# Setup of a two-layer graph kernel with hand-placed semaphores: constant rows, weight products and the step pipeline behind them

A Trainium2 kernel in raw Bass, reviewed for correctness before it was run.

## The reference

~~~python
import numpy as np
import jax
import jax.numpy as jnp
def _softmax(x, axis=-1):
    return jax.nn.softmax(x, axis=axis)
def _gelu(x):
    return jax.nn.gelu(x, approximate=True)
def _silu(x):
    return jax.nn.silu(x)
def _sigmoid(x):
    return jax.nn.sigmoid(x)
def _layernorm(x, axis=-1, eps=1e-05):
    m = jnp.mean(x, axis=axis, keepdims=True)
    v = jnp.var(x, axis=axis, keepdims=True)
    return (x - m) / jnp.sqrt(v + eps)
def _scatter_add(tgt, idx, src, axis=0):
    return tgt.at[idx].add(src)
def _segment_sum(src, seg, n):
    return jax.ops.segment_sum(src, seg, n)
kernel_name = 'mk_adj_resnorm_d2_adj_r2_9e1e99'
def setup_inputs(seed: int=0):
    np.random.seed(seed)
    _w = jnp.asarray
    def _rec_inputs():
        import jax
        import jax.numpy as jnp
        _gk = jax.random.key(seed)
        x = -0.0002928 + 1 * jax.random.normal(jax.random.fold_in(_gk, 1), (64, 128, 256), jnp.float32)
        _a = jax.random.bernoulli(jax.random.fold_in(_gk, 2), 0.0625, (64, 128, 128))
        _a = jnp.logical_or(_a, jnp.swapaxes(_a, -1, -2))
        _a = jnp.logical_or(_a, jnp.eye(128, dtype=bool))
        _af = _a.astype(jnp.float32)
        _af = _af * jax.random.uniform(jax.random.fold_in(_gk, 3), (64, 128, 128), jnp.float32, 0.05, 1)
        adj = _af
        return (x, adj)
    x, adj = _rec_inputs()
    def _L0_gnn_setup():
        import jax, jax.numpy as jnp
        import numpy as np
        B, N, DIN, DOUT, K = (4, 1024, 256, 256, 3)
        key = jax.random.key(seed)
        ks = jax.random.split(key, 8)
        X = jax.random.normal(ks[0], (B, N, DIN), dtype=jnp.float32)
        A = jax.random.uniform(ks[1], (B, N, N), dtype=jnp.float32)
        Wv = jax.random.normal(ks[2], (DIN, DOUT), dtype=jnp.float32) * 0.02
        bv = jax.random.normal(ks[3], (DOUT,), dtype=jnp.float32) * 0.02
        aw = jax.random.normal(ks[4], (2 * DOUT, 1), dtype=jnp.float32) * 0.05
        ab = jax.random.normal(ks[5], (1,), dtype=jnp.float32) * 0.05
        Wk = jax.random.normal(ks[6], (K, DIN, DOUT), dtype=jnp.float32) * 0.02
        bk = jax.random.normal(ks[7], (K, DOUT), dtype=jnp.float32) * 0.02
        return {'X': X, 'A': A, 'Wv': Wv, 'bv': bv, 'aw': aw, 'ab': ab, 'Wk': Wk, 'bk': bk}
    _L0_gnn_all = _L0_gnn_setup()
    _L0_gnn_in = {k: v for k, v in _L0_gnn_all.items() if k in ('Wv', 'bv', 'aw', 'ab', 'Wk', 'bk')}
    del _L0_gnn_all
    def _L1_gnn_setup():
        import jax, jax.numpy as jnp
        import numpy as np
        B, N, D = (8, 1024, 256)
        key = jax.random.key(seed)
        ks = jax.random.split(key, 8)
        scale = 0.5 / np.sqrt(D)
        x = jax.random.normal(ks[0], (B, N, D), dtype=jnp.float32)
        adj = jax.random.uniform(ks[1], (B, N, N), dtype=jnp.float32)
        Wq_w = jax.random.normal(ks[2], (D, D), dtype=jnp.float32) * scale
        Wk_w = jax.random.normal(ks[3], (D, D), dtype=jnp.float32) * scale
        Wv_w = jax.random.normal(ks[4], (D, D), dtype=jnp.float32) * scale
        Wq_b = jnp.zeros((D,), dtype=jnp.float32)
        Wk_b = jnp.zeros((D,), dtype=jnp.float32)
        Wv_b = jnp.zeros((D,), dtype=jnp.float32)
        return {'x': x, 'adj': adj, 'Wq_w': Wq_w, 'Wq_b': Wq_b, 'Wk_w': Wk_w, 'Wk_b': Wk_b, 'Wv_w': Wv_w, 'Wv_b': Wv_b}
    _L1_gnn_all = _L1_gnn_setup()
    _L1_gnn_in = {k: v for k, v in _L1_gnn_all.items() if k in ('Wq_w', 'Wq_b', 'Wk_w', 'Wk_b', 'Wv_w', 'Wv_b')}
    del _L1_gnn_all
    return {'x': x, 'adj': adj, 'L0_gnn_Wv': _L0_gnn_in['Wv'], 'L0_gnn_bv': _L0_gnn_in['bv'], 'L0_gnn_aw': _L0_gnn_in['aw'], 'L0_gnn_ab': _L0_gnn_in['ab'], 'L0_gnn_Wk': _L0_gnn_in['Wk'], 'L0_gnn_bk': _L0_gnn_in['bk'], 'L1_gnn_Wq_w': _L1_gnn_in['Wq_w'], 'L1_gnn_Wq_b': _L1_gnn_in['Wq_b'], 'L1_gnn_Wk_w': _L1_gnn_in['Wk_w'], 'L1_gnn_Wk_b': _L1_gnn_in['Wk_b'], 'L1_gnn_Wv_w': _L1_gnn_in['Wv_w'], 'L1_gnn_Wv_b': _L1_gnn_in['Wv_b']}
def reference(x, adj, L0_gnn_Wv, L0_gnn_bv, L0_gnn_aw, L0_gnn_ab, L0_gnn_Wk, L0_gnn_bk, L1_gnn_Wq_w, L1_gnn_Wq_b, L1_gnn_Wk_w, L1_gnn_Wk_b, L1_gnn_Wv_w, L1_gnn_Wv_b):
    import jax
    import jax.numpy as jnp
    def _L0_gnn_ref(X, A, Wv, bv, aw, ab, Wk, bk):
        import jax, jax.numpy as jnp
        import numpy as np
        B, N, DIN, DOUT, K = (4, 1024, 256, 256, 3)
        d = Wv.shape[1]
        Xw = X @ Wv + bv
        sj = Xw @ aw[:d, 0]
        si = Xw @ aw[d:, 0]
        e = jax.nn.leaky_relu(sj[:, None, :] + si[:, :, None] + ab[0], negative_slope=0.2)
        alpha_matrix = A * jnp.exp(e)
        transition = alpha_matrix / (jnp.sum(alpha_matrix, axis=-1, keepdims=True) + 1e-12)
        H = jnp.zeros(X.shape[:-1] + (d,), dtype=X.dtype)
        Xk = X
        for k in range(Wk.shape[0]):
            H = H + Xk @ Wk[k] + bk[k]
            Xk = jnp.einsum('bij,bjd->bid', transition, Xk)
        return jax.nn.relu(H)
    def _L1_gnn_ref(x, adj, Wq_w, Wq_b, Wk_w, Wk_b, Wv_w, Wv_b):
        import jax, jax.numpy as jnp
        import numpy as np
        B, N, D = (8, 1024, 256)
        query = jnp.einsum('bnd,od->bno', x, Wq_w) + Wq_b
        keyt = jnp.einsum('bnd,od->bno', x, Wk_w) + Wk_b
        value = jnp.einsum('bnd,od->bno', x, Wv_w) + Wv_b
        weight = jnp.einsum('bqd,bkd->bqk', query, keyt)
        weight = adj * jnp.exp(weight)
        weight = weight / jnp.sum(weight, axis=2, keepdims=True)
        return jnp.einsum('bqk,bkd->bqd', weight, value)
    x = _layernorm(x + _L0_gnn_ref(x, adj, L0_gnn_Wv, L0_gnn_bv, L0_gnn_aw, L0_gnn_ab, L0_gnn_Wk, L0_gnn_bk), axis=-1)
    x = _layernorm(x + _L1_gnn_ref(x, adj, L1_gnn_Wq_w, L1_gnn_Wq_b, L1_gnn_Wk_w, L1_gnn_Wk_b, L1_gnn_Wv_w, L1_gnn_Wv_b), axis=-1)
    return x
_drawn_inputs = setup_inputs
def setup_inputs(seed=0):
    import zlib
    import numpy as np
    out = dict(_drawn_inputs(seed))
    spreads = {'L1_gnn_Wq_b': (0.0, 0.1), 'L1_gnn_Wk_b': (0.0, 0.8), 'L1_gnn_Wv_b': (0.0, 0.1)}
    factors = {'L0_gnn_Wv': 3.628, 'L0_gnn_bv': 8.0, 'L0_gnn_aw': 3.695}
    for name, (base, spread) in spreads.items():
        noise = np.random.default_rng([zlib.crc32(name.encode()), seed]).standard_normal(out[name].shape)
        drawn = base * np.exp(spread * noise) if base else spread * noise
        out[name] = jnp.asarray(drawn.astype(out[name].dtype))
    for name, factor in factors.items():
        out[name] = (out[name] * factor).astype(out[name].dtype)
    return out
~~~

## The kernel before

This version failed with a data race:

~~~text
RaceCondition: Serialization hazard (Pool instruction with Q7 core 2 writing SBUF partitions 32-47 then Pool instruction with Q7 core 0 writing SBUF partitions 32-47): the earlier instruction is Pool instruction #11 and engine Pool is only synchronized with Pool instructions through #6 when the current instruction issues; two Q7 cores both reading, or both writing, the same 16 SBUF partitions at the same time can corrupt data and hang the Pool engine (seen on trn2 hardware). Make the Pool engine wait for the earlier instruction's completion before it issues the current one.
Earlier instruction:
I-217 :  PL TensorScalarAffineSelect out=[dt.float32@ident_set:[[128, 128], [1, 128]]] in=[R[Pool_val_1065353216_218], dt.float32@ident_set:[[128, 128], [1, 128]]] base=0 pattern=[[-1, 128]] channel_multiplier=1 compare_op=AluOpType.not_equal fill_value=nan  update:S[ident_set]++1
Current instruction:
I-222 :  PL Memset out=[dt.float32@adds_raw_set+16640:[[512, 1], [1, 256]]] mode=Const constant=730643660  update:S[adds_set]++1
~~~

~~~python
from contextlib import ExitStack
import concourse.bass as bass
from concourse import mybir
F32 = mybir.dt.float32
F32R = mybir.dt.float32r
BF16 = mybir.dt.bfloat16
ALU = mybir.AluOpType
ACT = mybir.ActivationFunctionType
B, N, D = 64, 128, 256
PG = 2
PAIRS = B // PG
C = D // 128
SLOPE = 0.2
ROW_EPS = 1e-12
LN_EPS = 1e-5
UNROLL = 4
LAGS = 4
W_COLS = 3 * D + 4
Z_COLS = D + 4
V_COLS = D + 2
VS_COLS = V_COLS + N
class Pair:
    def __init__(self, base, shift):
        self.base, self.shift = base, shift
    def exists(self):
        return not isinstance(self.base, int) or 0 <= self.base + self.shift < PAIRS
    def slot(self, ring):
        return (self.base + self.shift if isinstance(self.base, int) else self.shift) % ring
    def index(self):
        return self.base + self.shift
    def count(self, per_pair, extra):
        if isinstance(self.base, int):
            return per_pair * (self.base + self.shift) + extra
        return self.base * per_pair + (per_pair * self.shift + extra)
    def turns(self, ring, extra):
        whole = 16 * (self.shift // ring + extra) if not isinstance(self.base, int) else None
        if whole is None:
            return 16 * ((self.base + self.shift) // ring + extra)
        return self.base * (16 // ring) + whole
    def has(self, before):
        return not isinstance(self.base, int) or self.base + self.shift - before >= 0
def run_steps(engine, step):
    for p in range(UNROLL):
        step([Pair(0, p - lag) for lag in range(LAGS + 1)])
    with engine.Fori(UNROLL, PAIRS, UNROLL) as i:
        for k in range(UNROLL):
            step([Pair(i, k - lag) for lag in range(LAGS + 1)])
    for p in range(PAIRS, PAIRS + LAGS):
        step([Pair(0, p - lag) for lag in range(LAGS + 1)])
def wait(engine, sem, value):
    if not isinstance(value, int) or value > 0:
        engine.wait_ge(sem, value)
def two_layer_graph_kernel(nc, x, xt, adjt, columns, Wv0t, ab, Wk0, bk0, Wq1, Wk1, Wv1t, bv1, out):
    with ExitStack() as ctx:
        def sb(name, shape, dt=F32):
            return ctx.enter_context(nc.sbuf_tensor(name, shape, dt))
        def psum(name, shape):
            return ctx.enter_context(nc.psum_tensor(name, shape, F32))
        def sem(name):
            return ctx.enter_context(nc.semaphore(name))
        w_raw = sb("w_raw", [128, C, W_COLS])
        w_hi, w_lo = (sb(n, [128, C, W_COLS], F32R) for n in ("w_hi", "w_lo"))
        wv0t_raw = sb("wv0t_raw", [128, C, D])
        wq1_raw = sb("wq1_raw", [128, C, D])
        wk1_raw = sb("wk1_raw", [128, C, D])
        v_raw = sb("v_raw", [128, C, V_COLS])
        m_hi, m_lo = (sb(n, [128, C, D], F32R) for n in ("m_hi", "m_lo"))
        cols = sb("cols", [128, C, 5])
        ab_all = sb("ab_all", [128, 1])
        s_const = sb("s_const", [128, 4])
        u_col = sb("u_col", [128, C])
        c_const = sb("c_const", [128, 1])
        bv_all = sb("bv_all", [128, D])
        adds_raw = sb("adds_raw", [128, 2, D])
        adds_rest = sb("adds_rest", [128, 2, D])
        adds_hi, adds_mid, adds_low, adds = (
            sb(n, [128, 2, D], BF16) for n in ("adds_hi", "adds_mid", "adds_low", "adds"))
        ones_bf = sb("ones_bf", [128, 128], BF16)
        ones = sb("ones", [128, 128])
        ident = sb("ident", [128, 128])
        minus_half = sb("minus_half", [128, PG])
        xt_in = sb("xt_in", [128, 4, C, PG, N])
        x_in = sb("x_in", [128, 4, PG, D])
        adjt_in = sb("adjt_in", [128, 4, PG, N])
        y_out = sb("y_out", [128, 2, PG, D])
        xt_hi, xt_lo = (sb(n, [128, 2, C, PG, N], F32R) for n in ("xt_hi", "xt_lo"))
        s_cols = sb("s_cols", [128, PG, 4])
        z_hi, z_lo = (sb(n, [128, 2, PG, D], F32R) for n in ("z_hi", "z_lo"))
        e_full, e_slope, e_max, alpha, row_inv, t_all = (
            sb(n, [128, PG, N]) for n in ("e_full", "e_slope", "e_max", "alpha", "row_inv", "t_all"))
        t_hi, t_lo = (sb(n, [128, PG, N], F32R) for n in ("t_hi", "t_lo"))
        u_hi, u_lo = (sb(n, [128, PG, D], F32R) for n in ("u_hi", "u_lo"))
        y1 = sb("y1", [128, PG, D])
        stats1 = sb("stats1", [128, PG, 6])
        mean_var1 = sb("mean_var1", [128, PG, 2])
        var_eps1 = sb("var_eps1", [128, PG])
        rstd1 = sb("rstd1", [128, PG])
        x1 = sb("x1", [128, PG, D])
        x1t_hi, x1t_lo = (sb(n, [128, C, PG, N], F32R) for n in ("x1t_hi", "x1t_lo"))
        gv_hi, gv_lo = (sb(n, [128, PG, C, VS_COLS], F32R) for n in ("gv_hi", "gv_lo"))
        x1_bv = sb("x1_bv", [128, 2, PG, D])
        e_score, w_all = (sb(n, [128, PG, N]) for n in ("e_score", "w_all"))
        wt_hi, wt_lo = (sb(n, [128, PG, N], F32R) for n in ("wt_hi", "wt_lo"))
        v_hi, v_lo = (sb(n, [128, PG, V_COLS], F32R) for n in ("v_hi", "v_lo"))
        e_c, den, den_inv, o_scale = (sb(n, [128, PG]) for n in ("e_c", "den", "den_inv", "o_scale"))
        y2 = sb("y2", [128, PG, D])
        stats2 = sb("stats2", [128, PG, 6])
        mean_var2 = sb("mean_var2", [128, PG, 2])
        var_eps2 = sb("var_eps2", [128, PG])
        rstd2 = sb("rstd2", [128, PG])
        hu = psum("hu", [128, 2, PG, 2 * D])
        zs = psum("zs", [128, 2 * D])
        xg = psum("xg", [128, C, PG, N])
        vo = psum("vo", [128, PG, 2 * D])
        s_spread = zs[:, 0:PG * N].rearrange("p (g n) -> p g n", g=PG)
        row_sum = s_spread
        ld_w, ld_cols, ld_m, ld_v, ld_adds = (
            sem(n) for n in ("ld_w", "ld_cols", "ld_m", "ld_v", "ld_adds"))
        consts_set, adds_zero, adds_set, ident_set = (
            sem(n) for n in ("consts_set", "adds_zero", "adds_set", "ident_set"))
        setup_mm, setup_cols, setup_hi, setup_lo, adds_split = (
            sem(n) for n in ("setup_mm", "setup_cols", "setup_hi", "setup_lo", "adds_split"))
        xt_loaded = [sem(f"xt_loaded{n}") for n in range(4)]
        x_loaded = [sem(f"x_loaded{n}") for n in range(4)]
        adjt_loaded = [sem(f"adjt_loaded{n}") for n in range(4)]
        stored = [sem(f"stored{n}") for n in range(2)]
        xt_hi_set, xt_lo_set = sem("xt_hi_set"), sem("xt_lo_set")
        z_mm, xw_mm = sem("z_mm"), sem("xw_mm")
        z_hi_set, z_lo_set = sem("z_hi_set"), sem("z_lo_set")
        s_spread_mm, e_set, e_max_set, alpha_set = (
            sem(n) for n in ("s_spread_mm", "e_set", "e_max_set", "alpha_set"))
        row_sum_mm, row_inv_set, t_set, t_hi_set, t_lo_set = (
            sem(n) for n in ("row_sum_mm", "row_inv_set", "t_set", "t_hi_set", "t_lo_set"))
        u_mm, u_hi_set, u_lo_set, h_mm = (sem(n) for n in ("u_mm", "u_hi_set", "u_lo_set", "h_mm"))
        y1_set, stats1_set, mean1_set, var1_set, rstd1_set, x1_set = (
            sem(n) for n in ("y1_set", "stats1_set", "mean1_set", "var1_set", "rstd1_set", "x1_set"))
        x1t_mm, x1t_hi_set, x1t_lo_set = (sem(n) for n in ("x1t_mm", "x1t_hi_set", "x1t_lo_set"))
        g_mm, g_hi_set, g_lo_set, x1_bv_set = (
            sem(n) for n in ("g_mm", "g_hi_set", "g_lo_set", "x1_bv_set"))
        vs_mm, vs_read, v_lo_set, w_set, wt_hi_set, wt_lo_set = (
            sem(n) for n in ("vs_mm", "vs_read", "v_lo_set", "w_set", "wt_hi_set", "wt_lo_set"))
        o_mm, den_set, den_inv_set, o_scale_set, y2_set = (
            sem(n) for n in ("o_mm", "den_set", "den_inv_set", "o_scale_set", "y2_set"))
        stats2_set, mean2_set, var2_set, rstd2_set, y_out_set = (
            sem(n) for n in ("stats2_set", "mean2_set", "var2_set", "rstd2_set", "y_out_set"))
        by_chunk = "(c p) n -> p c n"
        block = ctx.enter_context(nc.Block())
        @block.sync
        def _(sp):
            def load(q):
                if q.has(4):
                    sp.wait_ge(xt_lo_set, q.count(1, -3))
                sp.dma_start(xt_in[:, q.slot(4)], xt[q.index()]).then_inc(xt_loaded[q.slot(4)], 16)
                if q.has(4):
                    sp.wait_ge(y1_set, q.count(1, -3))
                sp.dma_start(x_in[:, q.slot(4)], x[q.index()]).then_inc(x_loaded[q.slot(4)], 16)
                if q.has(4):
                    sp.wait_ge(w_set, q.count(1, -3))
                sp.dma_start(adjt_in[:, q.slot(4)], adjt[q.index()]).then_inc(adjt_loaded[q.slot(4)], 16)
            def store(q):
                sp.wait_ge(y_out_set, q.count(1, 1))
                sp.dma_start(out[q.index()], y_out[:, q.slot(2)]).then_inc(stored[q.slot(2)], 16)
            for n in range(UNROLL + 1):
                load(Pair(0, n))
            with sp.Fori(0, PAIRS - UNROLL - 4, UNROLL) as i:
                for k in range(UNROLL):
                    load(Pair(i, k + UNROLL + 1))
                    store(Pair(i, k))
            for n in range(PAIRS - UNROLL - 4, PAIRS):
                if n + UNROLL + 1 < PAIRS:
                    load(Pair(0, n + UNROLL + 1))
                store(Pair(0, n))
            for n in range(2):
                sp.wait_ge(stored[n], 16 * PAIRS // 2)
        @block.gpsimd
        def _(pool):
            nc.gpsimd.memset(adds_raw[:], 0.0).then_inc(adds_zero, 1)
            nc.gpsimd.memset(ident[:], 0.0).then_inc(ident_set, 1)
            nc.gpsimd.memset(ones[:], 1.0).then_inc(consts_set, 1)
            nc.gpsimd.memset(ones_bf[:], 1.0).then_inc(consts_set, 1)
            nc.gpsimd.memset(minus_half[:], -0.5).then_inc(consts_set, 1)
            pool.wait_ge(ident_set, 1)
            nc.gpsimd.affine_select(out=ident[:], in_=ident[:], compare_op=ALU.not_equal, fill=1.0, base=0,
                                    pattern=[[-1, 128]], channel_multiplier=1).then_inc(ident_set, 1)
            pool.wait_ge(adds_zero, 1)
            for r in (0, 32, 64):
                nc.gpsimd.memset(adds_raw[r:r + 1, 1, :], ROW_EPS).then_inc(adds_set, 1)
            pool.wait_ge(consts_set, 3)
            def step(q):
                q0, q1, q2, q3, q4 = q
                if q4.exists():
                    pool.wait_ge(vs_read, q4.count(2, 2))
                    wait(pool, wt_lo_set, q4.count(1, 0))
                    nc.gpsimd.tensor_tensor(w_all[:], adjt_in[:, q4.slot(4)], e_score[:], ALU.mult).then_inc(w_set, 1)
                    pool.wait_ge(wt_hi_set, q4.count(1, 1))
                    pool.wait_ge(w_set, q4.count(1, 1))
                    wait(pool, o_mm, q4.count(1, 0))
                    nc.gpsimd.tensor_tensor(wt_lo[:], w_all[:], wt_hi[:].bitcast(F32), ALU.subtract).then_inc(wt_lo_set, 1)
                if q0.exists():
                    pool.wait_ge(xt_hi_set, q0.count(1, 1))
                    if q0.has(2):
                        wait(pool, xw_mm, q0.count(1, -1))
                    nc.gpsimd.tensor_tensor(xt_lo[:, q0.slot(2)], xt_in[:, q0.slot(4)],
                                            xt_hi[:, q0.slot(2)].bitcast(F32), ALU.subtract).then_inc(xt_lo_set, 1)
                if q3.exists():
                    if not q3.has(1):
                        pool.wait_ge(ld_v, 32)
                    pool.wait_ge(x1_set, q3.count(1, 1))
                    if q3.has(2):
                        wait(pool, y2_set, q3.count(1, -1))
                    for g in range(PG):
                        last = nc.gpsimd.tensor_tensor(x1_bv[:, q3.slot(2), g], x1[:, g], bv_all[:], ALU.add)
                    last.then_inc(x1_bv_set, 1)
                if q4.exists():
                    pool.wait_ge(var2_set, q4.count(1, 1))
                    wait(pool, y_out_set, q4.count(1, 0))
                    nc.gpsimd.tensor_tensor(rstd2[:], var_eps2[:], minus_half[:], ALU.pow).then_inc(rstd2_set, 1)
                if q1.exists():
                    pool.wait_ge(e_max_set, q1.count(1, 1))
                    pool.wait_ge(adjt_loaded[q1.slot(4)], q1.turns(4, 1))
                    wait(pool, t_set, q1.count(1, 0))
                    nc.gpsimd.tensor_tensor(alpha[:], adjt_in[:, q1.slot(4)], e_max[:], ALU.mult).then_inc(alpha_set, 1)
                if q2.exists():
                    pool.wait_ge(var1_set, q2.count(1, 1))
                    wait(pool, x1_set, q2.count(1, 0))
                    nc.gpsimd.tensor_tensor(rstd1[:], var_eps1[:], minus_half[:], ALU.pow).then_inc(rstd1_set, 1)
            run_steps(pool, step)
        @block.scalar
        def _(act):
            for n, k in ((1, 0), (0, 1), (2, 2)):
                act.dma_start(w_raw[:, :, k * D:(k + 1) * D], Wk0[n].rearrange(by_chunk, p=128)).then_inc(ld_w, 16)
            act.dma_start(cols[:], columns).then_inc(ld_cols, 16)
            act.dma_start(wv0t_raw[:], Wv0t.rearrange(by_chunk, p=128)).then_inc(ld_cols, 16)
            act.dma_start(ab_all[:], ab.partition_broadcast(128)).then_inc(ld_cols, 16)
            act.dma_start(wq1_raw[:], Wq1.rearrange(by_chunk, p=128)).then_inc(ld_m, 16)
            act.dma_start(wk1_raw[:], Wk1.rearrange(by_chunk, p=128)).then_inc(ld_m, 16)
            act.wait_ge(adds_zero, 1)
            for r in (0, 32, 64):
                act.dma_start(adds_raw[r:r + 3, 0, :], bk0).then_inc(ld_adds, 16)
            act.dma_start(v_raw[:, :, 0:D], Wv1t.rearrange(by_chunk, p=128)).then_inc(ld_v, 16)
            act.dma_start(bv_all[:], bv1.partition_broadcast(128)).then_inc(ld_v, 16)
            act.wait_ge(ld_w, 48)
            act.wait_ge(setup_cols, 2)
            nc.scalar.copy(w_hi[:], w_raw[:]).then_inc(setup_hi, 1)
            act.wait_ge(setup_mm, 2)
            nc.scalar.copy(m_hi[:], hu[:, 0, 0, :].rearrange("p (c n) -> p c n", c=C)).then_inc(setup_hi, 1)
            act.wait_ge(setup_cols, 4)
            for g in range(PG):
                nc.scalar.copy(gv_hi[:, g, :, 0:V_COLS], v_raw[:]).then_inc(setup_hi, 1)
            def step(q):
                q0, q1, q2, q3, q4 = q
                if q3.exists():
                    act.wait_ge(x1t_mm, q3.count(1, 1))
                    nc.scalar.copy(x1t_hi[:], xg[:]).then_inc(x1t_hi_set, 1)
                if q4.exists():
                    act.wait_ge(w_set, q4.count(1, 1))
                    nc.scalar.copy(wt_hi[:], w_all[:]).then_inc(wt_hi_set, 1)
                if q2.exists():
                    act.wait_ge(t_set, q2.count(1, 1))
                    nc.scalar.copy(t_hi[:], t_all[:]).then_inc(t_hi_set, 1)
                def split_z(g):
                    act.wait_ge(z_mm, q1.count(2, 1 + g))
                    if q1.has(2):
                        wait(act, u_mm, q1.count(1, -1))
                    nc.scalar.copy(z_hi[:, q1.slot(2), g], zs[:, 0:D]).then_inc(z_hi_set, 1)
                if q1.exists():
                    split_z(0)
                if q2.exists():
                    act.wait_ge(u_mm, q2.count(1, 1))
                    nc.scalar.copy(u_hi[:], hu[:, q2.slot(2), :, 0:D]).then_inc(u_hi_set, 1)
                if q3.exists():
                    act.wait_ge(g_mm, q3.count(1, 1))
                    for c in range(C):
                        last = nc.scalar.activation(gv_hi[:, :, c, V_COLS:], xg[:, c], ACT.Identity,
                                                    bias=u_col[:, c:c + 1])
                    last.then_inc(g_hi_set, 1)
                if q1.exists():
                    split_z(1)
                if q0.exists():
                    act.wait_ge(xt_loaded[q0.slot(4)], q0.turns(4, 1))
                    if q0.has(2):
                        wait(act, xw_mm, q0.count(1, -1))
                    nc.scalar.copy(xt_hi[:, q0.slot(2)], xt_in[:, q0.slot(4)]).then_inc(xt_hi_set, 1)
                if q1.exists():
                    act.wait_ge(s_spread_mm, q1.count(1, 1))
                    wait(act, e_max_set, q1.count(1, 0))
                    for g in range(PG):
                        nc.scalar.activation(e_full[:, g], s_spread[:, g], ACT.Exp, bias=s_cols[:, g, 0:1])
                        last = nc.scalar.activation(e_slope[:, g], s_spread[:, g], ACT.Exp,
                                                    bias=s_cols[:, g, 2:3], scale=SLOPE)
                    last.then_inc(e_set, 1)
                if q3.exists():
                    for g in range(PG):
                        act.wait_ge(vs_mm, q3.count(2, 1 + g))
                        if g == 0:
                            wait(act, w_set, q3.count(1, 0))
                        nc.scalar.activation(e_score[:, g], vo[:, g, V_COLS:VS_COLS], ACT.Exp)
                        nc.scalar.activation(e_c[:, g:g + 1], vo[:, g, D:D + 1], ACT.Exp, bias=c_const[:])
                        nc.scalar.copy(v_hi[:, g, 0:D], vo[:, g, 0:D]).then_inc(vs_read, 1)
            act.wait_ge(setup_lo, 1)
            run_steps(act, step)
        @block.vector
        def _(dve):
            nc.vector.memset(w_raw[:, :, W_COLS - 1:W_COLS], 0.0)
            nc.vector.memset(v_raw[:, :, V_COLS - 1:V_COLS], 0.0)
            nc.vector.memset(v_hi[:, :, D:D + 1].bitcast(F32), 1.0)
            nc.vector.memset(v_hi[:, :, D + 1:D + 2].bitcast(F32), 0.0)
            nc.vector.memset(v_lo[:, :, D:D + 2].bitcast(F32), 0.0)
            nc.vector.memset(s_const[:, 3:4], 0.0).then_inc(setup_cols, 1)
            small = hu[:, 1, 0, :]
            dve.wait_ge(setup_mm, 1)
            wji = small[:, 0:2 * C].rearrange("p (c n) -> p c n", n=2)
            nc.vector.tensor_copy(w_raw[:, :, 3 * D:3 * D + 2], wji)
            nc.vector.tensor_scalar(w_raw[:, :, 3 * D + 2:3 * D + 3], wji[:, :, 0:1], SLOPE, None,
                                    ALU.mult).then_inc(setup_cols, 1)
            dve.wait_ge(ld_cols, 48)
            nc.vector.tensor_scalar(s_const[:, 0:1], small[:, 8:9], ab_all[:], None, ALU.add)
            nc.vector.tensor_scalar(s_const[:, 2:3], small[:, 8:9], ab_all[:], SLOPE, ALU.add, ALU.mult)
            nc.vector.tensor_copy(s_const[:, 1:2], small[:, 9:10])
            dve.wait_ge(setup_mm, 3)
            nc.vector.tensor_copy(u_col[:], small[:, 16:16 + C])
            nc.vector.tensor_copy(c_const[:], small[:, 24:25]).then_inc(setup_cols, 1)
            dve.wait_ge(ld_v, 32)
            nc.vector.tensor_copy(v_raw[:, :, D:D + 1],
                                  small[:, 20:20 + C].rearrange("p (c n) -> p c n", n=1)).then_inc(setup_cols, 1)
            dve.wait_ge(setup_hi, 1)
            nc.vector.tensor_tensor(w_lo[:], w_raw[:], w_hi[:].bitcast(F32), ALU.subtract).then_inc(setup_lo, 1)
            dve.wait_ge(setup_hi, 2)
            nc.vector.tensor_tensor(m_lo[:], hu[:, 0, 0, :].rearrange("p (c n) -> p c n", c=C),
                                    m_hi[:].bitcast(F32), ALU.subtract).then_inc(setup_lo, 1)
            dve.wait_ge(setup_hi, 2 + PG)
            for g in range(PG):
                nc.vector.tensor_tensor(gv_lo[:, g, :, 0:V_COLS], v_raw[:], gv_hi[:, g, :, 0:V_COLS].bitcast(F32),
                                        ALU.subtract).then_inc(setup_lo, 1)
            dve.wait_ge(ld_adds, 48)
            dve.wait_ge(adds_set, 3)
            nc.vector.tensor_copy(adds_hi[:], adds_raw[:]).then_inc(adds_split, 1)
            dve.wait_ge(adds_split, 1)
            nc.vector.tensor_tensor(adds_rest[:], adds_raw[:], adds_hi[:], ALU.subtract).then_inc(adds_split, 1)
            dve.wait_ge(adds_split, 2)
            nc.vector.tensor_copy(adds_mid[:], adds_rest[:]).then_inc(adds_split, 1)
            dve.wait_ge(adds_split, 3)
            nc.vector.tensor_tensor(adds_low[:], adds_rest[:], adds_mid[:], ALU.subtract).then_inc(adds_split, 1)
            dve.wait_ge(adds_split, 4)
            nc.vector.tensor_copy(adds[0:32], adds_hi[0:32]).then_inc(adds_split, 1)
            nc.vector.tensor_copy(adds[32:64], adds_mid[32:64]).then_inc(adds_split, 1)
            nc.vector.tensor_copy(adds[64:128], adds_low[64:128]).then_inc(adds_split, 1)
            def step(q):
                q0, q1, q2, q3, q4 = q
                if q3.exists():
                    dve.wait_ge(x1t_hi_set, q3.count(1, 1))
                    nc.vector.tensor_tensor(x1t_lo[:], xg[:], x1t_hi[:].bitcast(F32), ALU.subtract).then_inc(x1t_lo_set, 1)
                if q2.exists():
                    dve.wait_ge(t_hi_set, q2.count(1, 1))
                    nc.vector.tensor_tensor(t_lo[:], t_all[:], t_hi[:].bitcast(F32), ALU.subtract).then_inc(t_lo_set, 1)
                def split_z(g):
                    dve.wait_ge(z_hi_set, q1.count(2, 1 + g))
                    nc.vector.tensor_tensor(s_cols[:, g], zs[:, D:Z_COLS], s_const[:], ALU.add)
                    nc.vector.tensor_tensor(z_lo[:, q1.slot(2), g], zs[:, 0:D], z_hi[:, q1.slot(2), g].bitcast(F32),
                                            ALU.subtract).then_inc(z_lo_set, 1)
                if q1.exists():
                    split_z(0)
                if q2.exists():
                    dve.wait_ge(u_hi_set, q2.count(1, 1))
                    nc.vector.tensor_tensor(u_lo[:], hu[:, q2.slot(2), :, 0:D], u_hi[:].bitcast(F32),
                                            ALU.subtract).then_inc(u_lo_set, 1)
                if q3.exists():
                    dve.wait_ge(g_hi_set, q3.count(1, 1))
                    for c in range(C):
                        last = nc.vector.scalar_tensor_tensor(
                            out=gv_lo[:, :, c, V_COLS:], in0=xg[:, c], scalar=u_col[:, c:c + 1],
                            in1=gv_hi[:, :, c, V_COLS:].bitcast(F32), op0=ALU.add, op1=ALU.subtract)
                    last.then_inc(g_lo_set, 1)
                if q4.exists():
                    dve.wait_ge(o_mm, q4.count(1, 1))
                    nc.vector.tensor_tensor(den[:], vo[:, :, D], e_c[:], ALU.mult).then_inc(den_set, 1)
                    dve.wait_ge(den_set, q4.count(1, 1))
                    nc.vector.reciprocal(den_inv[:], den[:]).then_inc(den_inv_set, 1)
                    dve.wait_ge(den_inv_set, q4.count(1, 1))
                    nc.vector.tensor_tensor(o_scale[:], den_inv[:], e_c[:], ALU.mult).then_inc(o_scale_set, 1)
                    dve.wait_ge(x1_bv_set, q4.count(1, 1))
                    dve.wait_ge(o_scale_set, q4.count(1, 1))
                    for g in range(PG):
                        last = nc.vector.scalar_tensor_tensor(
                            out=y2[:, g], in0=vo[:, g, 0:D], scalar=o_scale[:, g:g + 1],
                            in1=x1_bv[:, q4.slot(2), g], op0=ALU.mult, op1=ALU.add)
                    last.then_inc(y2_set, 1)
                    dve.wait_ge(y2_set, q4.count(1, 1))
                    for g in range(PG):
                        last = nc.vector.bn_stats(stats2[:, g], y2[:, g])
                    last.then_inc(stats2_set, 1)
                    dve.wait_ge(stats2_set, q4.count(1, 1))
                if q1.exists():
                    split_z(1)
                if q4.exists():
                    for g in range(PG):
                        last = nc.vector.bn_aggr(mean_var2[:, g], stats2[:, g])
                    last.then_inc(mean2_set, 1)
                    dve.wait_ge(mean2_set, q4.count(1, 1))
                    nc.vector.tensor_scalar(var_eps2[:], mean_var2[:, :, 1], LN_EPS, None, ALU.add).then_inc(var2_set, 1)
                if q2.exists():
                    dve.wait_ge(h_mm, q2.count(1, 1))
                    dve.wait_ge(x_loaded[q2.slot(4)], q2.turns(4, 1))
                    nc.vector.scalar_tensor_tensor(out=y1[:], in0=hu[:, q2.slot(2), :, D:2 * D], scalar=0.0,
                                                   in1=x_in[:, q2.slot(4)], op0=ALU.max, op1=ALU.add).then_inc(y1_set, 1)
                    dve.wait_ge(y1_set, q2.count(1, 1))
                    for g in range(PG):
                        last = nc.vector.bn_stats(stats1[:, g], y1[:, g])
                    last.then_inc(stats1_set, 1)
                    dve.wait_ge(stats1_set, q2.count(1, 1))
                if q1.exists():
                    wait(dve, alpha_set, q1.count(1, 0))
                    dve.wait_ge(e_set, q1.count(1, 1))
                    nc.vector.tensor_tensor(e_max[:], e_full[:], e_slope[:], ALU.max).then_inc(e_max_set, 1)
                if q2.exists():
                    for g in range(PG):
                        last = nc.vector.bn_aggr(mean_var1[:, g], stats1[:, g])
                    last.then_inc(mean1_set, 1)
                    dve.wait_ge(mean1_set, q2.count(1, 1))
                    nc.vector.tensor_scalar(var_eps1[:], mean_var1[:, :, 1], LN_EPS, None, ALU.add).then_inc(var1_set, 1)
                if q4.exists():
                    dve.wait_ge(rstd2_set, q4.count(1, 1))
                    wait(dve, stored[q4.slot(2)], q4.turns(2, 0))
                    for g in range(PG):
                        last = nc.vector.tensor_scalar(y_out[:, q4.slot(2), g], y2[:, g], mean_var2[:, g, 0:1],
                                                       rstd2[:, g:g + 1], ALU.subtract, ALU.mult)
                    last.then_inc(y_out_set, 1)
                if q2.exists():
                    dve.wait_ge(rstd1_set, q2.count(1, 1))
                    wait(dve, x1_bv_set, q2.count(1, 0))
                    for g in range(PG):
                        last = nc.vector.tensor_scalar(x1[:, g], y1[:, g], mean_var1[:, g, 0:1],
                                                       rstd1[:, g:g + 1], ALU.subtract, ALU.mult)
                    last.then_inc(x1_set, 1)
                if q3.exists():
                    for g in range(PG):
                        dve.wait_ge(vs_read, q3.count(2, 1 + g))
                        last = nc.vector.tensor_tensor(v_lo[:, g, 0:D], vo[:, g, 0:D], v_hi[:, g, 0:D].bitcast(F32),
                                                       ALU.subtract)
                    last.then_inc(v_lo_set, 1)
                if q1.exists():
                    dve.wait_ge(row_sum_mm, q1.count(1, 1))
                    nc.vector.reciprocal(row_inv[:], row_sum).then_inc(row_inv_set, 1)
                    dve.wait_ge(row_inv_set, q1.count(1, 1))
                    nc.vector.tensor_tensor(t_all[:], alpha[:], row_inv[:], ALU.mult).then_inc(t_set, 1)
            run_steps(dve, step)
        @block.tensor
        def _(pe):
            mm = nc.tensor.matmul
            def split_product(to, stationary, moving, start, stop):
                terms = [(s[i], m[j]) for s, m in zip(stationary, moving) for i, j in ((0, 0), (0, 1), (1, 0))]
                for n, (s, m) in enumerate(terms):
                    last = mm(to, s, m, start=start and n == 0, stop=stop and n == len(terms) - 1,
                              skip_group_check=True)
                return last
            small = hu[:, 1, 0, :]
            pe.wait_ge(ld_cols, 48)
            for c in range(C):
                for o in range(C):
                    last = mm(small[:, 2 * c:2 * c + 2], wv0t_raw[:, o, c * 128:(c + 1) * 128], cols[:, o, 0:2],
                              start=(o == 0), stop=(o == C - 1))
            for o in range(C):
                last = mm(small[:, 8:10], cols[:, o, 2:3].to_broadcast([128, 128]), cols[:, o, 0:2],
                          start=(o == 0), stop=(o == C - 1))
            last.then_inc(setup_mm, 1)
            pe.wait_ge(ld_m, 32)
            for c in range(C):
                for o in range(C):
                    last = mm(hu[:, 0, 0, c * D:(c + 1) * D], wq1_raw[:, o, c * 128:(c + 1) * 128], wk1_raw[:, o, :],
                              start=(o == 0), stop=(o == C - 1))
            last.then_inc(setup_mm, 1)
            pe.wait_ge(setup_cols, 2)
            for c in range(C):
                for o in range(C):
                    mm(small[:, 16 + c:17 + c], wk1_raw[:, o, c * 128:(c + 1) * 128], cols[:, o, 3:4],
                       start=(o == 0), stop=(o == C - 1))
                for o in range(C):
                    mm(small[:, 20 + c:21 + c], wq1_raw[:, o, c * 128:(c + 1) * 128], cols[:, o, 4:5],
                       start=(o == 0), stop=(o == C - 1))
            for o in range(C):
                last = mm(small[:, 24:25], cols[:, o, 3:4].to_broadcast([128, 128]), cols[:, o, 4:5],
                          start=(o == 0), stop=(o == C - 1))
            last.then_inc(setup_mm, 1)
            pe.wait_ge(ident_set, 2)
            pe.wait_ge(consts_set, 3)
            pe.wait_ge(adds_split, 7)
            pe.wait_ge(setup_lo, 2 + PG)
            def weights(lo, hi):
                return [(w_hi[:, c, lo:hi], w_lo[:, c, lo:hi]) for c in range(C)]
            def step(q):
                q0, q1, q2, q3, q4 = q
                def xt_of(g):
                    return [(xt_hi[:, q1.slot(2), c, g], xt_lo[:, q1.slot(2), c, g]) for c in range(C)]
                if q1.exists():
                    pe.wait_ge(xt_lo_set, q1.count(1, 1))
                    if q1.has(2):
                        wait(pe, y1_set, q1.count(1, -1))
                    split_product(hu[:, q1.slot(2), 0], xt_of(0), weights(0, 2 * D), True, False)
                    wait(pe, row_inv_set, q1.count(1, 0))
                    split_product(zs[:, 0:Z_COLS], xt_of(0), weights(2 * D, W_COLS), True, True).then_inc(z_mm, 1)
                if q2.exists():
                    pe.wait_ge(t_lo_set, q2.count(1, 1))
                    pe.wait_ge(z_lo_set, q2.count(2, 2))
                    for g in range(PG):
                        last = split_product(hu[:, q2.slot(2), g, 0:D], [(t_hi[:, g], t_lo[:, g])],
                                             [(z_hi[:, q2.slot(2), g], z_lo[:, q2.slot(2), g])], False, False)
                    last.then_inc(u_mm, 1)
                if q3.exists():
                    pe.wait_ge(x1t_lo_set, q3.count(1, 1))
                    for c in range(C):
                        last = split_product(
                            xg[:, c], [(m_hi[:, k, c * 128:(c + 1) * 128], m_lo[:, k, c * 128:(c + 1) * 128])
                                       for k in range(C)],
                            [(x1t_hi[:, k], x1t_lo[:, k]) for k in range(C)], True, True)
                    last.then_inc(g_mm, 1)
                if q4.exists():
                    pe.wait_ge(wt_lo_set, q4.count(1, 1))
                    pe.wait_ge(v_lo_set, q4.count(1, 1))
                    for g in range(PG):
                        last = split_product(vo[:, g, 0:V_COLS], [(wt_hi[:, g], wt_lo[:, g])],
                                             [(v_hi[:, g], v_lo[:, g])], True, True)
                    last.then_inc(o_mm, 1)
                if q1.exists():
                    pe.wait_ge(z_lo_set, q1.count(2, 1))
                    split_product(zs[:, 0:Z_COLS], xt_of(1), weights(2 * D, W_COLS), True, True).then_inc(z_mm, 1)
                    split_product(hu[:, q1.slot(2), 1], xt_of(1), weights(0, 2 * D), True, False).then_inc(xw_mm, 1)
                if q2.exists():
                    pe.wait_ge(u_lo_set, q2.count(1, 1))
                    for g in range(PG):
                        mm(hu[:, q2.slot(2), g, D:2 * D], ones_bf[:], adds[:, 0], start=False, stop=False,
                           skip_group_check=True)
                        last = split_product(hu[:, q2.slot(2), g, D:2 * D], [(t_hi[:, g], t_lo[:, g])],
                                             [(u_hi[:, g], u_lo[:, g])], False, True)
                    last.then_inc(h_mm, 1)
                if q1.exists():
                    pe.wait_ge(z_lo_set, q1.count(2, 2))
                    for g in range(PG):
                        last = nc.tensor.transpose(s_spread[:, g], s_cols[:, g, 1:2].to_broadcast([128, N]), ident[:])
                    last.then_inc(s_spread_mm, 1)
                if q3.exists():
                    pe.wait_ge(g_lo_set, q3.count(1, 1))
                    wait(pe, y2_set, q3.count(1, 0))
                    for g in range(PG):
                        split_product(vo[:, g, 0:VS_COLS], [(x1t_hi[:, c, g], x1t_lo[:, c, g]) for c in range(C)],
                                      [(gv_hi[:, g, c], gv_lo[:, g, c]) for c in range(C)],
                                      True, True).then_inc(vs_mm, 1)
                if q1.exists():
                    pe.wait_ge(alpha_set, q1.count(1, 1))
                    mm(row_sum, ones[:], alpha[:], start=True, stop=False, skip_group_check=True)
                    mm(row_sum, ones_bf[:], adds[:, 1], start=False, stop=True,
                       skip_group_check=True).then_inc(row_sum_mm, 1)
                if q2.exists():
                    pe.wait_ge(x1_set, q2.count(1, 1))
                    wait(pe, g_lo_set, q2.count(1, 0))
                    for g in range(PG):
                        for c in range(C):
                            last = nc.tensor.transpose(xg[:, c, g], x1[:, g, c * 128:(c + 1) * 128], ident[:])
                    last.then_inc(x1t_mm, 1)
            run_steps(pe, step)
def kernel(**inputs):
    import numpy as np
    import concourse.bacc as bacc
    from concourse.bass_utils import run_bass_kernel_spmd
    a = {k: np.asarray(v) for k, v in inputs.items()}
    x, adj = a["x"], a["adj"]
    aw = a["L0_gnn_aw"][:, 0]
    columns = np.stack([aw[:D], aw[D:], a["L0_gnn_bv"], a["L1_gnn_Wq_b"], a["L1_gnn_Wk_b"]], axis=-1)
    arrays = {
        "x": x.reshape(PAIRS, PG, N, D).transpose(0, 2, 1, 3),
        "xt": x.reshape(PAIRS, PG, N, C, 128).transpose(0, 4, 3, 1, 2),
        "adjt": adj.reshape(PAIRS, PG, N, N).transpose(0, 3, 1, 2),
        "columns": columns.reshape(C, 128, 5).transpose(1, 0, 2),
        "Wv0t": a["L0_gnn_Wv"].T,
        "ab": a["L0_gnn_ab"],
        "Wk0": a["L0_gnn_Wk"],
        "bk0": a["L0_gnn_bk"],
        "Wq1": a["L1_gnn_Wq_w"],
        "Wk1": a["L1_gnn_Wk_w"],
        "Wv1t": a["L1_gnn_Wv_w"].T,
        "bv1": a["L1_gnn_Wv_b"],
    }
    nc = bacc.Bacc("TRN2", target_bir_lowering=False, num_devices=1)
    feed, args = {}, []
    for name, value in arrays.items():
        value = np.ascontiguousarray(value)
        feed[f"in_{name}"] = value
        args.append(nc.dram_tensor(f"in_{name}", value.shape, F32, kind="ExternalInput").ap())
    args.append(nc.dram_tensor("out", (PAIRS, N, PG, D), F32, kind="ExternalOutput").ap())
    two_layer_graph_kernel(nc, *args)
    result = run_bass_kernel_spmd(nc, [feed], core_ids=[0]).results[0]["out"]
    return np.ascontiguousarray(result.transpose(0, 2, 1, 3).reshape(B, N, D))
~~~

## The change

The kernel runs two graph layers, each with a residual and a layer norm, over 32 pairs of graphs. Five engines work on pairs at staggered stages, and dependencies between engines are explicit semaphore waits. The change moves the three one-row writes of `ROW_EPS` into `adds_raw` from GpSimd to VectorE. The vector engine waits for GpSimd's zero fill first, so GpSimd issues only 128-partition instructions and no two Q7 cores meet on the same partitions.

~~~diff
--- before.py
+++ after.py
@@ -181,11 +181,8 @@
             nc.gpsimd.memset(minus_half[:], -0.5).then_inc(consts_set, 1)
             pool.wait_ge(ident_set, 1)
             nc.gpsimd.affine_select(out=ident[:], in_=ident[:], compare_op=ALU.not_equal, fill=1.0, base=0,
                                     pattern=[[-1, 128]], channel_multiplier=1).then_inc(ident_set, 1)
-            pool.wait_ge(adds_zero, 1)
-            for r in (0, 32, 64):
-                nc.gpsimd.memset(adds_raw[r:r + 1, 1, :], ROW_EPS).then_inc(adds_set, 1)
             pool.wait_ge(consts_set, 3)
             def step(q):
                 q0, q1, q2, q3, q4 = q
                 if q4.exists():
@@ -306,8 +303,11 @@
             nc.vector.memset(v_hi[:, :, D:D + 1].bitcast(F32), 1.0)
             nc.vector.memset(v_hi[:, :, D + 1:D + 2].bitcast(F32), 0.0)
             nc.vector.memset(v_lo[:, :, D:D + 2].bitcast(F32), 0.0)
             nc.vector.memset(s_const[:, 3:4], 0.0).then_inc(setup_cols, 1)
+            dve.wait_ge(adds_zero, 1)
+            for r in (0, 32, 64):
+                nc.vector.memset(adds_raw[r:r + 1, 1, :], ROW_EPS).then_inc(adds_set, 1)
             small = hu[:, 1, 0, :]
             dve.wait_ge(setup_mm, 1)
             wji = small[:, 0:2 * C].rearrange("p (c n) -> p c n", n=2)
             nc.vector.tensor_copy(w_raw[:, :, 3 * D:3 * D + 2], wji)
~~~

## The check

The check is the build for the chip, then a run in the instruction-level simulator with its race detector on. The run must end, and the outputs must be finite and agree with the reference within bounds. The ways it can end:

A. it passes
B. a data race: two accesses to the same memory (SBUF, PSUM or DRAM) that nothing orders, a PSUM bank conflict among them
C. a semaphore race: a wait that different increments can meet, or an increment or clear that is not ordered with a wait and can change what the wait sees
D. deadlock or hang: instructions wait on each other for ever, whether the build finds the cycle, the simulator stops, or the run times out
E. NaN or inf turns up in an output or on the way
F. wrong values: finite, but they differ from the reference by more than the check allows
G. a read of memory that was never written or still holds another tile's data, or an access out of bounds
H. the build refuses the kernel: no space, an operand or instruction that the hardware rules do not allow, or a check of the builder such as low-precision accumulation
I. the chip stops the program with an error

## The review, before the run

**The moved writes.** `dve.wait_ge(adds_zero, 1)` orders the three memsets after GpSimd's fill of `adds_raw`. The ACT DMAs write `adds_raw[r:r + 3, 0, :]` and the memsets write plane 1, so the bytes are disjoint. The split waits `ld_adds` 48 (3 × 16) and `adds_set` 3, and all three `adds_set` increments now come from VectorE. Start partitions 0, 32 and 64 are ordinary. `adds_zero` is GpSimd's first increment, so the new wait closes no cycle.

**GpSimd.** Every remaining instruction covers 128 partitions, so each core stays on its own 16. The reported hazard is gone.

**Loop, SBUF.**
- `t_hi`: `t_set` follows `row_sum_mm`, which follows the previous pair's `h_mm` in PE order.
- `z_hi`: ring of 2, guarded by `u_mm`.
- `e_c` and `v_hi`: written after `vs_mm`, which waits `y2_set`.
- `x1`: rewritten after `x1_bv_set` and, through `x1t_hi_set`, after the transposes.
- `y_out`: guarded by `stored[...]`.
- Input rings of 4: released by `xt_lo_set`, `y1_set` and `w_set`, with one DMA in flight per semaphore.

**Loop, PSUM.** `hu` takes 4 banks, `zs` 1, `xg` 1 and `vo` 2, which makes 8.
- `zs`: ACT reads, VectorE waits `z_hi_set`, PE waits `z_lo_set`; `row_sum` waits `alpha_set`, and the next z waits `row_inv_set`.
- `xg`: `x1t_hi_set`, `x1t_lo_set`, `g_hi_set` and `g_lo_set` keep one engine on the bank at a time.
- `vo`: `vs_read`, `v_lo_set`, `o_mm` and `y2_set` do the same.
- `hu`: alternate pairs use different banks, and `y1_set` guards reuse.

**Counts and deadlock.** SP loads pairs 0–4, then 5–28 in the loop, then 29–31. It stores 0–23, then 24–31. Load 4's adjacency part waits `w_set` 1, which step 4 reaches without that load. The order of the engines inside a step has no cycle. `turns` gives 0 for pairs 0 and 1 at base 4.

**Numerics.** The `W1 | W0 | W2` order matches the nested propagation. The max of two exponentials equals the leaky ReLU exponent. The query-only factor in layer two cancels. The hi/lo products keep near-fp32 accuracy. The padding columns are memset, so no NaN enters.

**Least trusted place: setup traffic on `small = hu[:, 1, 0, :]`.** This is one 2 KiB bank.
- PE writes columns 0–3 and 8–9, then raises `setup_mm` to 1.
- VectorE reads `wji` (columns 0–3). The `SLOPE` product into `w_raw` raises `setup_cols` to 2.
- Only after that increment does VectorE read `small[:, 8:9]` twice and `small[:, 9:10]` once, for `s_const`.
- PE runs `pe.wait_ge(setup_cols, 2)` and then writes columns 16, 17, 20, 21 and 24 of the same bank on all 128 partitions.

Nothing orders the three `s_const` reads before those matmuls. `setup_cols` 3 comes later, on the `c_const` copy, and that copy itself needs `setup_mm` 3. PE's other waits there, `ld_cols` and `ld_m`, concern DMAs.

The columns differ, so no value is overwritten. However, the Trainium skill's PSUM page says two engines on the same bank and quadrant collide at any address, and that semaphores must guard by bank. The wait on `setup_cols` 2 covers only the first two reads of the bank.

In time, PE probably arrives late, behind `ld_m` and four fp32 products. The earlier message, though, judges by what an engine is "synchronized with … through", so slack would not excuse the gap. That failure stopped at an early GpSimd memset, so these matmuls were probably never reached. The repair is to raise the awaited increment after the `s_const` reads.

Chances: A 0.33, B 0.55, C 0.02, D 0.03, E 0.01, F 0.03, G 0.01, H 0.01, I 0.01.

Forecast: B

## The result

The version failed with a data race.

~~~text
PsumBankConflict: PSUM bank conflict (core 0): PE WRITE(hu) and the earlier DVE READ(hu) both use PSUM bank 2, partitions 0-31, and nothing orders them: the earlier instruction is DVE instruction #14 and engine PE is only synchronized with DVE instructions through #11. Two engines may not access one 2048-byte PSUM bank within the same 32-partition quadrant at the same time, reads included and whether or not their bytes overlap (here partitions 0-127 on DVE and 0-127 on PE): the bank is one single-ported RAM per partition and the hardware does not arbitrate. On trn2 the NEFF runs to completion and NRT reports TRAINIUM_NC_ERROR_TYPE_PSUM_COLLISION (NRT_EXEC_COMPLETED_WITH_ERR, code 1004), a colliding read can return corrupted data and a colliding Activation or DVE write is mostly dropped; measured for every pairing of a PE write, an Activation read or write and a DVE read or write in one block, clean across quadrants and across banks. Order the two with a semaphore wait, or put them on different banks. (neuron-cc's scheduler fences such pairs, in a pass concourse does not run; Tile serializes the accesses to each PSUM bank.)
Prior Instruction I-806 : DVE TensorCopy out=[dt.float32@s_const_set+1:[[4, 128], [1, 1]]] in=[dt.float32@hu_set+1033:[[2048, 128], [1, 1]]] 
Current Instruction I-1402 :  PE Matmult wait:S[setup_cols]>=2 out=[dt.float32@hu_set+1040:[[2048, 128], [1, 1]]] in=[dt.float32@cols_set+3:[[10, 128], [1, 1]], dt.float32@wk1_raw_set:[[512, 128], [1, 128]]] start_tensor_calc=True stop_tensor_calc=False tile_size=(128, 128) tile_position=(0, 0) 
~~~

## The repair

A later version passed the same check. Against the failing version:

~~~diff
--- before.py
+++ after.py
@@ -307,7 +307,7 @@
             dve.wait_ge(adds_zero, 1)
             for r in (0, 32, 64):
                 nc.vector.memset(adds_raw[r:r + 1, 1, :], ROW_EPS).then_inc(adds_set, 1)
-            small = hu[:, 1, 0, :]
+            small, small1 = hu[:, 1, 0, :], hu[:, 1, 1, :]
             dve.wait_ge(setup_mm, 1)
             wji = small[:, 0:2 * C].rearrange("p (c n) -> p c n", n=2)
             nc.vector.tensor_copy(w_raw[:, :, 3 * D:3 * D + 2], wji)
@@ -318,11 +318,11 @@
             nc.vector.tensor_scalar(s_const[:, 2:3], small[:, 8:9], ab_all[:], SLOPE, ALU.add, ALU.mult)
             nc.vector.tensor_copy(s_const[:, 1:2], small[:, 9:10])
             dve.wait_ge(setup_mm, 3)
-            nc.vector.tensor_copy(u_col[:], small[:, 16:16 + C])
-            nc.vector.tensor_copy(c_const[:], small[:, 24:25]).then_inc(setup_cols, 1)
+            nc.vector.tensor_copy(u_col[:], small1[:, 16:16 + C])
+            nc.vector.tensor_copy(c_const[:], small1[:, 24:25]).then_inc(setup_cols, 1)
             dve.wait_ge(ld_v, 32)
             nc.vector.tensor_copy(v_raw[:, :, D:D + 1],
-                                  small[:, 20:20 + C].rearrange("p (c n) -> p c n", n=1)).then_inc(setup_cols, 1)
+                                  small1[:, 20:20 + C].rearrange("p (c n) -> p c n", n=1)).then_inc(setup_cols, 1)
             dve.wait_ge(setup_hi, 1)
             nc.vector.tensor_tensor(w_lo[:], w_raw[:], w_hi[:].bitcast(F32), ALU.subtract).then_inc(setup_lo, 1)
             dve.wait_ge(setup_hi, 2)
@@ -453,7 +453,7 @@
                     last = mm(to, s, m, start=start and n == 0, stop=stop and n == len(terms) - 1,
                               skip_group_check=True)
                 return last
-            small = hu[:, 1, 0, :]
+            small, small1 = hu[:, 1, 0, :], hu[:, 1, 1, :]
             pe.wait_ge(ld_cols, 48)
             for c in range(C):
                 for o in range(C):
@@ -469,16 +469,15 @@
                     last = mm(hu[:, 0, 0, c * D:(c + 1) * D], wq1_raw[:, o, c * 128:(c + 1) * 128], wk1_raw[:, o, :],
                               start=(o == 0), stop=(o == C - 1))
             last.then_inc(setup_mm, 1)
-            pe.wait_ge(setup_cols, 2)
             for c in range(C):
                 for o in range(C):
-                    mm(small[:, 16 + c:17 + c], wk1_raw[:, o, c * 128:(c + 1) * 128], cols[:, o, 3:4],
+                    mm(small1[:, 16 + c:17 + c], wk1_raw[:, o, c * 128:(c + 1) * 128], cols[:, o, 3:4],
                        start=(o == 0), stop=(o == C - 1))
                 for o in range(C):
-                    mm(small[:, 20 + c:21 + c], wq1_raw[:, o, c * 128:(c + 1) * 128], cols[:, o, 4:5],
+                    mm(small1[:, 20 + c:21 + c], wq1_raw[:, o, c * 128:(c + 1) * 128], cols[:, o, 4:5],
                        start=(o == 0), stop=(o == C - 1))
             for o in range(C):
-                last = mm(small[:, 24:25], cols[:, o, 3:4].to_broadcast([128, 128]), cols[:, o, 4:5],
+                last = mm(small1[:, 24:25], cols[:, o, 3:4].to_broadcast([128, 128]), cols[:, o, 4:5],
                           start=(o == 0), stop=(o == C - 1))
             last.then_inc(setup_mm, 1)
             pe.wait_ge(ident_set, 2)
~~~

## Which parts matter

Each of these was run through the same check:

- only the part of the repair at lines 310 to 310 (from `small = hu[:, 1, 0, :]`) of the failing version: failed with a data race, as before
- only the part of the repair at lines 456 to 456 (from `small = hu[:, 1, 0, :]`) of the failing version: failed with a data race, as before
- the repair without its part at lines 321 to 325 (from `nc.vector.tensor_copy(u_col[:], small[:, 16:16 + C])`) of the failing version: read memory that it had not written, or went out of bounds ("RuntimeError: Attempt to read data for psum tensor hu (id: 1) accessed memory that's uninitialized")
- the repair without its part at lines 472 to 481 (from `pe.wait_ge(setup_cols, 2)`) of the failing version: failed with a data race, as before

## Why

**The fault.** During setup, PE and VectorE share the PSUM bank behind `small = hu[:, 1, 0, :]`. `hu` has 2048 fp32 per partition and `small` starts at element 1024. That is byte 4096, or bank 2.

Each engine's order in the failing version:

- PE writes columns 0–3 and 8–9, and `setup_mm` reaches 1.
- VectorE waits for that. It copies `wji` and multiplies part of it by `SLOPE`; the second of these raises `setup_cols` to 2.
- VectorE then reads the same bank three more times, for `s_const`: `small[:, 8:9]` twice and `small[:, 9:10]` once. None of the three carries an increment.
- PE runs `pe.wait_ge(setup_cols, 2)` and writes columns 16 onward of the same bank.

**The tool's numbers.** VectorE's first six instructions are memsets, and the three moved memsets are 7–9. The `wji` copy is 10, the `SLOPE` product 11, and the `s_const` reads are 12, 13 and 14. The increment PE awaits sits on 11, which matches "only synchronized with DVE instructions through #11". Instruction 14 reads `hu_set+1033`, column 9. The matmul writes `hu_set+1040`, column 16. Its operands `cols_set+3` and `wk1_raw_set` identify the first matmul of the third setup group. The bytes are disjoint, but the rule applies per bank and quadrant.

Instructions 12 and 13 have the same gap; the message names only 14. The next `setup_cols` increment is on the `c_const` copy. That copy waits for `setup_mm` 3, which this matmul group raises, so it cannot order the earlier reads.

**Relation to the change.** The PSUM lines are the same before and after the change. The moved memsets, with their wait, come before them and shift VectorE's numbering by three. The older version stopped on the GpSimd hazard. No run shows whether it would otherwise have reached this conflict.

**The repair.** It moves the third matmul group to `small1 = hu[:, 1, 1, :]`. That starts at element 1536, in bank 3, so PE no longer writes bank 2 while VectorE may be reading it.

- Without the part at 472–481, PE keeps writing bank 2 and the race returns. This part removes the conflict.
- Without the part at 321–325, VectorE reads columns of `small` that no setup matmul now writes, and the run ends on uninitialized `hu`. This part makes the reader follow the writer.
- Lines 310 and 456 only define the name `small1`. Each alone leaves the race as before.

The repair is a real cure, because the two accesses now use different banks. VectorE's reads of `small1` still wait for `setup_mm` 3. Before the main steps reuse these banks, PE waits for `adds_split` 7 and `setup_lo` 2 + PG, which VectorE raises after these reads.

The repair also drops `pe.wait_ge(setup_cols, 2)`. By the code it is no longer needed: the moved matmuls read only `wk1_raw`, `wq1_raw` and `cols`, covered by `ld_cols` and `ld_m`. The deletion belongs to the 472–481 part, so no run separates it from the move.

Moving the second `setup_cols` increment to the last `s_const` copy should also order the pair, at the price of a later start for PE and ACT (not run).

## On a chip

It can do harm: the Trainium skill's PSUM page reports that a PE write and a VectorE read in one bank and quadrant raise a collision error, status 1004, and that the colliding read mostly returns wrong data, which here could put bad values in `s_const`. Whether the two really overlap in time is not shown; PE reaches the matmul only after the `ld_m` loads and four products, so on a given run the overlap may not happen.

## The review in hindsight

The review forecast the right letter and named the exact place. The deciding step was to locate the increment rather than accept the wait: "Only after that increment does VectorE read `small[:, 8:9]` twice and `small[:, 9:10]` once, for `s_const`." It then checked PE's other waits and the next `setup_cols` increment, and found that none closes the gap. The message confirms this, with column 9 read by instruction 14 and column 16 written by PE.

It was also right not to let timing settle the question: PE probably arrives late, but the detector judges by synchronization.

Its finding that the moved `adds_raw` memsets and the remaining GpSimd code are safe is supported too. The repair touches neither, and that version passed.

Its proposed repair, a later increment, differs from the one made and was not run.

## What to carry to other kernels

When one engine waits on another's semaphore before writing a PSUM bank, find the instruction that carries the increment and list every access to that bank after it in the other engine's code. That wait orders none of those accesses, so look for another wait that does, even when the columns are disjoint, because two engines collide by bank and quadrant. When a matmul output moves to another bank, move every read of it in the same edit; leaving the reads behind gave an uninitialized read here. A change that clears one race report may only let the run reach an older one.
